# A change to a kernel

A Trainium2 kernel in raw Bass. Each change is traced through the code before it is run; then its result is given, and at the end why.

## The inputs

From the reference program:

~~~python
kernel_name = 'mk_seq_postln_d1_jaxref_r4_b56138'
_drawn_inputs = setup_inputs
def setup_inputs(seed: int=0):
    np.random.seed(seed)
    _w = jnp.asarray
    def _L0_attn_setup():
        import jax, jax.numpy as jnp
        import numpy as np
        import math
        D_MODEL = 512
        NUM_HEADS = 16
        HEAD_DIM = D_MODEL // NUM_HEADS
        key = jax.random.key(seed)
        k_x, k_wqkv, k_bqkv, k_wo, k_bo = jax.random.split(key, 5)
        B, S = (2, 512)
        scale = 1.0 / math.sqrt(D_MODEL)
        return {'x': jax.random.normal(k_x, (B, S, D_MODEL), dtype=jnp.float32), 'w_qkv': jax.random.normal(k_wqkv, (3 * D_MODEL, D_MODEL), dtype=jnp.float32) * scale, 'b_qkv': jax.random.normal(k_bqkv, (3 * D_MODEL,), dtype=jnp.float32) * 0.01, 'w_out': jax.random.normal(k_wo, (D_MODEL, D_MODEL), dtype=jnp.float32) * scale, 'b_out': jax.random.normal(k_bo, (D_MODEL,), dtype=jnp.float32) * 0.01}
    _L0_attn_in = _L0_attn_setup()
    def _L0_ffn_setup():
        import jax, jax.numpy as jnp
        import numpy as np
        ZERO_POINT = 128.0
        def _dequant(wq, scale):
            return (wq.astype(jnp.float32) - ZERO_POINT) * scale[:, None]
        key = jax.random.key(seed)
        ks = jax.random.split(key, 7)
        H, I = (512, 2048)
        B, S = (2, 512)
        hidden_state = jax.random.normal(ks[0], (B, S, H), dtype=jnp.float32)
        gate_w = jax.random.randint(ks[1], (I, H), 0, 64, dtype=jnp.int32)
        up_w = jax.random.randint(ks[2], (I, H), 0, 64, dtype=jnp.int32)
        down_w = jax.random.randint(ks[3], (H, I), 0, 64, dtype=jnp.int32)
        gate_scale = jax.random.uniform(ks[4], (I,), dtype=jnp.float32) * 0.02
        up_scale = jax.random.uniform(ks[5], (I,), dtype=jnp.float32) * 0.02
        down_scale = jax.random.uniform(ks[6], (H,), dtype=jnp.float32) * 0.02
        return {'hidden_state': hidden_state, 'gate_w': gate_w, 'gate_scale': gate_scale, 'up_w': up_w, 'up_scale': up_scale, 'down_w': down_w, 'down_scale': down_scale}
    _L0_ffn_in = _L0_ffn_setup()
    _d = {'L0_attn_x': _L0_attn_in['x'], 'L0_attn_w_qkv': _L0_attn_in['w_qkv'], 'L0_attn_b_qkv': _L0_attn_in['b_qkv'], 'L0_attn_w_out': _L0_attn_in['w_out'], 'L0_attn_b_out': _L0_attn_in['b_out'], 'L0_ffn_gate_w': _L0_ffn_in['gate_w'], 'L0_ffn_gate_scale': _L0_ffn_in['gate_scale'], 'L0_ffn_up_w': _L0_ffn_in['up_w'], 'L0_ffn_up_scale': _L0_ffn_in['up_scale'], 'L0_ffn_down_w': _L0_ffn_in['down_w'], 'L0_ffn_down_scale': _L0_ffn_in['down_scale']}
    _x0 = _d['L0_attn_x']
    _d['L0_attn_x'] = jax.random.normal(jax.random.fold_in(jax.random.key(seed), 1), (4, 512, 512), dtype=_x0.dtype)
    del _x0
    return _d
def setup_inputs(seed=0):
    import zlib
    import numpy as np
    out = dict(_drawn_inputs(seed))
    spreads = {}
    factors = {}
    for name, (base, spread) in spreads.items():
        noise = np.random.default_rng([zlib.crc32(name.encode()), seed]).standard_normal(out[name].shape)
        drawn = base * np.exp(spread * noise) if base else spread * noise
        out[name] = jnp.asarray(drawn.astype(out[name].dtype))
    for name, factor in factors.items():
        out[name] = (out[name] * factor).astype(out[name].dtype)
    return out
~~~

## The kernel

This version passes the check below. Parts that the changes do not touch are left out, as marked.

~~~python
import concourse.bass as bass
from concourse import mybir
from contextlib import ExitStack
from itertools import chain
def postln_block_kernel(nc: bass.Bass, x, w_qkv, b_qkv, w_out, b_out, gate_w, gate_scale, up_w, up_scale,
                        down_w, down_scale, out):
    F32, F32R, I32, U32 = mybir.dt.float32, mybir.dt.float32r, mybir.dt.int32, mybir.dt.uint32
    ALU, ACT = mybir.AluOpType, mybir.ActivationFunctionType
    P = 128
    B, S, D = x.shape
    HD = 32
    H = D // HD
    I = gate_w.shape[0]
    ND = D // P
    NT = S // P
    NI = I // P
    HG = P // HD
    NG = H // HG
    NE = 3 * D
    QH = NT // 2
# ... lines 21 to 28 stand in the diff
    EXACT = 4096
    FLOOR = -3.0e38
    TPR = 4
    NROUND = (NE + D) // (P * TPR)
    STACK = 3 * HD
    STACK_DMAS = 6 * 16
    def tasks_of(hf):
        pairs = [(hf, kb, heads, (QH * hf, QH * hf + 1)) for kb in range(QH * hf + 1) for heads in ((0, 1), (2, 3))]
        return pairs + [(hf, QH * hf + 1, tuple(range(HG)), (QH * hf + 1,))]
    TASKS = tasks_of(0) + tasks_of(1)
# ... lines 39 to 75 stand in the diff
            self.place = {job: before + n for n, job in enumerate(jobs)}
        def bank(self, *job):
            return self.place[job] % 2
        def done(self, *job):
            return self.batches * (PER_BATCH // 2) + self.place[job] // 2 + 1
        def before_it(self, *job):
            return None if self.place[job] < 2 else self.done(*job) - 1
    front_jobs = Jobs(0, FRONT, 0)
    def jobs_of(b, first, ahead):
        if first:
            return Jobs(0, batch_jobs(True, ahead), len(FRONT))
        return Jobs(b - 1, batch_jobs(False, ahead), len(FRONT) + IN_FIRST)
    def jobs_before(b):
        return Jobs(b - 1, batch_jobs(False, True), len(FRONT) + IN_FIRST - PER_BATCH)
    y1_dram = nc.dram_tensor("y1_scratch", (B * S, D), F32, kind="Internal").ap()
# ... lines 91 to 93 left out
    assert NI // TPR == B
# ... lines 95 to 106 left out
    HIDS = NT
    SHIFTS = 4
    TURNS = list(range(9)) + [("y", 0)] + list(range(9, 12)) + [("y", 2)] + list(range(12, NI))
# ... lines 110 to 117 stand in the diff
    with ctx:
        def sb(name, shape, dt=F32, where=ctx):
            return where.enter_context(nc.sbuf_tensor(name, shape, dt))
# ... lines 121 to 125 left out
        x_tok = sb("x_tok", [P, NT, D])
        xT_hi = sb("xT_hi", [P, ND, S], F32R)
        xT_lo = sb("xT_lo", [P, ND, S], F32R)
        z_tok = sb("z_tok", [P, NT, D])
# ... lines 130 to 140 left out
        wT_hi = sb("wT_hi", [P, ND, NE + D], F32R, att)
        wT_lo = sb("wT_lo", [P, ND, NE + D], F32R, att)
# ... lines 143 to 146 left out
        v_tok = sb("v_tok", [P, NT, D], F32, att)
        v_next = sb("v_next", [P, NT, D], F32, att)
        attT_hi = sb("attT_hi", [P, NG, S], F32R, att)
        attT_lo = sb("attT_lo", [P, NG, S], F32R, att)
# ... lines 151 to 193 left out
        bank = [ctx.enter_context(nc.psum_tensor(f"bank{i}", [P, 512], F32)) for i in range(8)]
# ... lines 195 to 209 left out
        pj_full = sem_pair("pj_full")
        pj_drained = sem_pair("pj_drained")
# ... lines 212 to 220 left out
        pv_full = sem("pv_full")
        v_placed = sem("v_placed")
        inv_kept = sem("inv_kept")
        att_hi_done = sem("att_hi_done")
        att_ready = sem("att_ready")
        z_done = sem("z_done")
        stat_done = sem("stat_done")
        mv_done = sem("mv_done")
        var_done = sem("var_done")
        rstd_done = sem("rstd_done")
        y1_done = sem("y1_done")
# ... lines 232 to 263 left out
        def wait_alone(eng, sem, value):
            value = eng.to_reg(value) if not isinstance(value, int) else value
            eng.wait_ge(consts_ready, 1)
            eng.wait_ge(sem, value)
# ... lines 268 to 294 left out
        def _(sp):
# ... lines 296 to 302 left out
            with nc.allow_non_contiguous_dma(reason="a bias per partition"):
                for j in range(HG):
                    sp.dma_start(bias_qk[j:P:HG, :],
                                 b_qkv[0:2 * D].rearrange("(c j d) -> j d c", j=HG, d=HD)[j]).then_inc(bias_loaded, 16)
            sp.dma_start(bias_v[:, :], b_qkv[2 * D:3 * D].partition_broadcast(P)).then_inc(bias_loaded, 16)
# ... lines 308 to 312 left out
            def stack(jobs, b, r):
                wait_alone(sp, pj_drained[jobs.bank("k", r)], jobs.done("k", r))
                if r >= 2:
                    wait_alone(sp, score_full, (b * NG + r - 1) * STEPS)
# ... lines 317 to 320 left out
            stack(front_jobs, 0, 0)
            stack(front_jobs, 0, 1)
            def store_y1(b):
                for t in range(NT):
                    wait_alone(sp, y1_done, b * NT + t + 1)
# ... lines 326 to 330 left out
            def batch(b, first, ahead):
                jobs = jobs_of(b, first, ahead)
                if not first:
                    wait_alone(sp, scanned, b * SCANS)
                if ahead:
                    sp.dma_start(x_tok[:, :, :], of_batch(x_v, b + 1)).then_inc(x_loaded, 16)
                else:
                    sp.wait_ge(y1_stored, 16 * NT)
                    sp.dma_start(x_tok[:, :, :], y1_v[0]).then_inc(x_loaded, 16)
                for g in range(NG):
                    if ("k", g + 2) in jobs.place:
                        stack(jobs, b, g + 2)
                    if g == 1:
# ... lines 344 to 356 stand in the diff
                batch(b, False, True)
            batch(B - 1, False, False)
            def load_piece(m):
# ... lines 360 to 364 left out
            sp.wait_ge(score_full, B * NG * STEPS)
# ... lines 366 to 371 left out
            sp.wait_ge(scanned, B * SCANS)
# ... lines 373 to 375 left out
            store_y1(B - 1)
            sp.wait_ge(y1_stored, 16 * B * NT)
# ... lines 378 to 389 left out
            with sp.Fori(1, B - 1) as b:
                ffn_batch(b, True)
            ffn_batch(B - 1, False)
            store_out(B - 1)
            sp.wait_ge(out_stored, 16 * B * NT)
        @block.gpsimd
        def _(pool):
# ... lines 397 to 403 left out
            nc.gpsimd.affine_select(out=causal[:, S - P:S], in_=causal[:, S - P:S], compare_op=ALU.is_ge, fill=FLOOR,
                                    base=0, pattern=[[-1, P]], channel_multiplier=1).then_inc(consts_ready, 1)
            pool.wait_ge(bias_loaded, 16 * (HG + 2))
# ... lines 407 to 446 stand in the diff
                pool.wait_ge(var2_done, B + t)
                nc.gpsimd.tensor_tensor(ln_rstd[:, t:t + 1], ln_var[:, t:t + 1], half_power[:, t:t + 1],
                                        ALU.pow).then_inc(rstd2_done, 1)
        @block.scalar
        def _(act):
            act.wait_ge(consts_ready, 1)
            nc.scalar.activation(ln_rstd[:, :], half_power[:, :], ACT.Exp).then_inc(pT_evicted[0], 1)
            with act.Fori(0, NROUND // 2) as r:
                for s in range(TPR):
                    act.wait_ge(w_full, r * TPR + s + 1)
                    nc.scalar.activation(by_row(wT_hi, r * (TPR * P) + s * P),
                                         w_bank[s][:, :].rearrange("p (c j d) -> p c j d", c=ND, j=HG),
                                         ACT.Copy).then_inc(w_hi_done, 1)
            act.wait_ge(bias_loaded, 16 * (HG + 2))
            def x_hi(jobs, c):
                act.wait_ge(pj_full[jobs.bank("x", c)], jobs.done("x", c))
                nc.scalar.activation(xT_hi[:, c, :], pj[jobs.bank("x", c)][:, :], ACT.Copy).then_inc(x_hi_done, 1)
            def qk_hi(jobs, b, kind, r):
                n = "qk".index(kind)
                act.wait_ge(pj_full[jobs.bank(kind, r)], jobs.done(kind, r))
# ... lines 467 to 470 left out
                                     bias=bias_qk[:, chunk:chunk + 1]).then_inc(qk_hi_done, 1)
            def exponential(b, v, r):
                g, qb, j = score_at(v, r)
# ... lines 474 to 485 stand in the diff
                    act.wait_ge(att_ready, b * NG + g)
                nc.scalar.activation(attT[:, :], pj[jobs.bank("r", g)][:, :], ACT.Copy).then_inc(inv_kept, 1)
            def att_hi(jobs, b, g):
                act.wait_ge(pj_drained[jobs.bank("r", g)], jobs.done("r", g))
                nc.scalar.activation(attT_hi[:, g, :], attT[:, :], ACT.Copy).then_inc(att_hi_done, 1)
            for c in range(ND):
                x_hi(front_jobs, c)
            for r in range(2):
                if r == 1:
                    with act.Fori(NROUND // 2, NROUND) as r2:
                        for s in range(TPR):
                            act.wait_ge(w_full, r2 * TPR + s + 1)
                            nc.scalar.activation(wT_hi[:, :, bass.ds(r2 * (TPR * P) + s * P, P)],
                                                 w_bank[s][:, :].rearrange("p (c e) -> p c e", c=ND),
                                                 ACT.Copy).then_inc(w_hi_done, 1)
                for n, kind in enumerate("qk"):
# ... lines 502 to 504 left out
                    qk_hi(front_jobs, 0, kind, r)
# ... lines 506 to 515 left out
            def batch(b, first, ahead):
                jobs, over = jobs_of(b, first, ahead), filled(first, ahead)
                for g in range(NG):
                    for s in range(STEPS):
                        v, r = 2 * g + s // PER_HALF, s % PER_HALF
                        at = g * STEPS + s
# ... lines 522 to 527 stand in the diff
                            exponential(b, v + 1, r - 1)
                        if s in TASK_STEPS and TASK_STEPS.index(s) % 2 == 0:
                            evict_task(act, b, g * BLOCKS + TASK_STEPS.index(s),
                                       lambda o, i: nc.scalar.activation(o, i, ACT.Copy))
                        if s == 0 and g > 0:
# ... lines 533 to 546 stand in the diff
                            scan(b, SCAN_STEPS.index(at))
                if not ahead:
                    keep_inverse(jobs, b, NG - 1)
                    att_hi(jobs, b, NG - 1)
                    for n in range(len(SCAN_STEPS), SCANS):
                        scan(b, n)
            batch(0, True, True)
            with act.Fori(1, B - 1) as b:
                batch(b, False, True)
            batch(B - 1, False, False)
            def evict_piece(n, weights):
                act.wait_ge(piece_full, n + 1)
                nc.scalar.activation(piece_place(PIECES[n], weights),
                                     piece_bank[n % 2][:, :].rearrange("p (c e) -> p c e", c=TPR),
                                     ACT.Copy).then_inc(piece_evicted(PIECES[n])[0], 1)
# ... lines 562 to 565 left out
            def hidden_hi(b, i):
                act.wait_ge(hid_done, b * NI + i + 1)
                nc.scalar.activation(hid_hi[:, i % HIDS, :], hid[:, i % 2, :], ACT.Copy).then_inc(hid_hi_done, 1)
            def y_hi(b):
                act.wait_ge(up_full, (b + 1) * NI)
                for c in range(ND):
                    act.wait_ge(yT_kept, b * ND + c + 1)
                    nc.scalar.activation(xT_hi[:, c, :], yT_next[:, c, :], ACT.Copy).then_inc(yT_hi_done, 1)
# ... lines 574 to 592 left out
            def ffn_batch(b, ahead):
                turns = turns_of(ahead)
                for n, i in enumerate(turns):
                    if isinstance(i, tuple):
                        for c in (i[1], i[1] + 1):
                            act.wait_ge(yT_full, (b - 1) * ND + c + 1)
                            nc.scalar.activation(yT_next[:, c, :], (gate_acc, up_acc)[c % 2][n % 2][:, :],
                                                 ACT.Copy).then_inc(yT_kept, 1)
# ... lines 601 to 609 left out
        def _(dve):
            nc.vector.memset(ln_stat[:, :, :], 0.0).then_inc(pT_evicted[1], 1)
            nc.vector.memset(ln_mv[:, :, :], 0.0).then_inc(d_done, 1)
            with dve.Fori(0, NROUND // 2) as r:
                for s in range(TPR):
                    first = r * (TPR * P) + s * P
                    dve.wait_ge(w_hi_done, r * TPR + s + 1)
                    nc.vector.tensor_tensor(by_row(wT_lo, first),
                                            w_bank[s][:, :].rearrange("p (c j d) -> p c j d", c=ND, j=HG),
                                            by_row(wT_hi, first).bitcast(F32), ALU.subtract).then_inc(w_free, 1)
            dve.wait_ge(bias_loaded, 16 * (HG + 2))
            dve.wait_ge(consts_ready, 1)
            def x_lo(jobs, count, c):
                dve.wait_ge(x_hi_done, count + c + 1)
                nc.vector.tensor_tensor(xT_lo[:, c, :], pj[jobs.bank("x", c)][:, :], xT_hi[:, c, :].bitcast(F32),
                                        ALU.subtract).then_inc(pj_drained[jobs.bank("x", c)], 1)
            def qk_lo(jobs, b, kind, r):
# ... lines 627 to 629 left out
                nc.vector.scalar_tensor_tensor(
                    out=(q_lo, k_lo)[n][:, :], in0=pj[jobs.bank(kind, r)][:, :], scalar=bias_qk[:, chunk:chunk + 1],
                    in1=(q_hi, k_hi)[n][:, :].bitcast(F32), op0=ALU.add,
                    op1=ALU.subtract).then_inc(pj_drained[jobs.bank(kind, r)], 1)
            def values(jobs, t):
                dve.wait_ge(pj_full[jobs.bank("v", t)], jobs.done("v", t))
                nc.vector.tensor_tensor(v_next[:, t, :], pj[jobs.bank("v", t)][:, :], bias_v[:, :],
                                        ALU.add).then_inc(pj_drained[jobs.bank("v", t)], 1)
# ... lines 638 to 649 left out
            def normalise(jobs, b, g):
                dve.wait_ge(inv_kept, b * NG + g + 1)
                dve.wait_ge(pv_full, b * NG + g + 1)
                nc.vector.tensor_tensor(attT[:, :], pv_acc[g % 2][:, :], attT[:, :], ALU.mult).then_inc(pj_drained[jobs.bank("r", g)], 1)
# ... lines 654 to 657 left out
            def variance(b, mv, var):
                dve.wait_ge(mv, (b + 1) * NT)
                nc.vector.tensor_scalar(ln_var[:, :], ln_mv[:, :, 1], EPS, None, ALU.add).then_inc(var, 1)
            def apply_norm(b, t, rstd, done):
                dve.wait_ge(rstd, b + 1)
                nc.vector.tensor_scalar(z_tok[:, t, :], z_tok[:, t, :], ln_mv[:, t, 0:1], ln_rstd[:, t:t + 1],
                                        ALU.subtract, ALU.mult).then_inc(done, 1)
# ... lines 665 to 668 left out
            with dve.Fori(NROUND // 2, NROUND) as r:
                for s in range(TPR):
                    col = bass.ds(r * (TPR * P) + s * P, P)
                    dve.wait_ge(w_hi_done, r * TPR + s + 1)
                    nc.vector.tensor_tensor(wT_lo[:, :, col], w_bank[s][:, :].rearrange("p (c e) -> p c e", c=ND),
                                            wT_hi[:, :, col].bitcast(F32), ALU.subtract).then_inc(w_free, 1)
# ... lines 675 to 680 left out
            def outputs(jobs, kind, b, t):
                dve.wait_ge(pj_full[jobs.bank(kind, t)], jobs.done(kind, t))
                if t == 0:
                    dve.wait_ge(res_ready, b + 1)
                nc.vector.tensor_tensor(z_tok[:, t, :], pj[jobs.bank(kind, t)][:, :], z_tok[:, t, :],
                                        ALU.add).then_inc(pj_drained[jobs.bank(kind, t)], 1)
            def output_statistics(jobs, kind, b, t):
                dve.wait_ge(pj_drained[jobs.bank(kind, t)], jobs.done(kind, t))
                statistics(b, t, stat_done, mv_done)
            def shift_piece(m):
                dve.wait_ge(fw_loaded[m % INTS], 16 * (m // INTS + 1))
                if m >= SHIFTS:
                    dve.wait_ge(piece_full, PIECES.index(WEIGHTS[m - SHIFTS]) + 1)
# ... lines 694 to 701 left out
            def batch(b, first, ahead):
                jobs, over = jobs_of(b, first, ahead), filled(first, ahead)
                for g in range(NG):
                    for s in range(STEPS):
                        v, r = 2 * g + s // PER_HALF, s % PER_HALF
                        at = g * STEPS + s
                        take(jobs, b, over.get(at, []))
                        if ahead or v + 1 < HALVES:
                            tile_max(b, v + 1, r)
                        if s in TASK_STEPS and TASK_STEPS.index(s) % 2 == 1:
# ... lines 712 to 730 stand in the diff
                    for m in range(SHIFTS):
                        shift_piece(m)
                    dve.wait_ge(scanned, B * SCANS)
                    nc.vector.tensor_reduce(scan_rows[:, :], scan_sums[:, :], mybir.AxisListType.X, ALU.max).then_inc(scan_rows_done, 1)
                    for t in range(NT):
                        outputs(jobs, "f", b, t)
                        output_statistics(jobs, "f", b, t)
            batch(0, True, True)
            with dve.Fori(1, B - 1) as b:
                batch(b, False, True)
            batch(B - 1, False, False)
# ... lines 742 to 749 left out
            def y_lo(b):
                for c in range(ND):
                    dve.wait_ge(yT_hi_done, b * ND + c + 1)
                    nc.vector.tensor_tensor(xT_lo[:, c, :], yT_next[:, c, :], xT_hi[:, c, :].bitcast(F32),
# ... lines 754 to 800 left out
            for t in range(NT):
# ... lines 802 to 805 left out
                if t > 0:
                    apply_norm(LAST + t - 1, t - 1, rstd2_done, out_done)
            apply_norm(LAST + NT - 1, NT - 1, rstd2_done, out_done)
        @block.tensor
        def _(pe):
            pe.wait_ge(consts_ready, 1)
            def transpose_weights(r):
                for s in range(TPR):
# ... lines 814 to 816 left out
                    for c in range(ND):
                        last = nc.tensor.transpose(w_bank[s][:, c * P:(c + 1) * P], w_stage[r][:, s, c * P:(c + 1) * P],
                                                   ident[:, :])
                    last.then_inc(w_full, 1)
            def bank_for(jobs, *job):
                if jobs.before_it(*job) is not None:
                    pe.wait_ge(pj_drained[jobs.bank(*job)], jobs.before_it(*job))
                return pj[jobs.bank(*job)]
            def transpose_x(jobs, b, c):
                if c == 0:
                    pe.wait_ge(x_loaded, b * 16 + 16)
# ... lines 828 to 850 stand in the diff
                for c in range(ND):
                    for n, (a, w) in enumerate(((xT_hi, wT_hi), (xT_hi, wT_lo), (xT_lo, wT_hi))):
                        last = nc.tensor.matmul(acc[:, :], a[:, c, tok], w[:, c, 2 * D:3 * D], start=c == 0 and n == 0,
                                                stop=c == ND - 1 and n == 2)
                        if c == ND - 1 and n == 2:
                            last.then_inc(pj_full[jobs.bank("v", t)], 1)
                        yield
# ... lines 858 to 867 left out
            def transpose_task(b, g, i):
# ... lines 869 to 876 left out
                for m, (j, qb) in enumerate(blocks):
                    last = nc.tensor.transpose(pT[n % 2][:, m * P:(m + 1) * P], probs[qb][:, j, kb * P:(kb + 1) * P],
                                               ident[:, :])
                last.then_inc(pT_full, 1)
            def weighted_values(jobs, first, b, g, m):
                if m == 0 and not (first and g < 2):
                    old, r = (jobs, g - 2) if g >= 2 else (jobs_before(b), g - 2 + NG)
                    pe.wait_ge(pj_drained[old.bank("r", r)], old.done("r", r))
                hf, kb, _, qbs = TASKS[PRODUCTS[m][0]]
                if g == 0 and kb == qbs[-1] or g == 0 and kb == QH * hf and m != 1:
                    pe.wait_ge(v_placed, b * NT + kb + 1)
                for i in PRODUCTS[m]:
                    n = g * BLOCKS + i
                    pe.wait_ge(pT_evicted[n % 2], b * (NG * BLOCKS // 2) + n // 2 + 2)
                q = slice(qbs[0] * P, (qbs[-1] + 1) * P)
                w = len(qbs) * P
                for j in range(HG):
                    i = next(i for i in PRODUCTS[m] if j in TASKS[i][2])
                    first_col = TASKS[i][2].index(j) * w
                    h = g * HG + j
                    last = nc.tensor.matmul(pv_acc[g % 2][j * HD:(j + 1) * HD, q], v_tok[:, kb, h * HD:(h + 1) * HD],
                                            probsT[:, (g * BLOCKS + i) % SLOTS, first_col:first_col + w],
                                            start=kb == 0, stop=kb == qbs[-1])
                if m == len(PRODUCTS) - 1:
                    last.then_inc(pv_full, 1)
            def transpose_inverse(jobs, b, g):
                acc = bank_for(jobs, "r", g)
                pe.wait_ge(inv_done, b * HALVES + 2 * g + 2)
                for qb in range(NT):
                    last = nc.tensor.transpose(acc[:, qb * P:(qb + 1) * P],
                                               inv_wide[:, qb, :, :].rearrange("p j d -> p (j d)"), ident[:, :])
                last.then_inc(pj_full[jobs.bank("r", g)], 1)
# ... lines 909 to 917 stand in the diff
            pe.wait_ge(w_free, NROUND * TPR)
# ... lines 919 to 925 stand in the diff
                    next(work)
            next(work, None)
            def project_out(jobs, kind, b, t):
                acc = bank_for(jobs, kind, t)
                tok = slice(t * P, (t + 1) * P)
                for c in range(NG):
                    if t == 0:
                        pe.wait_ge(att_ready, b * NG + c + 1)
                    for n, (a, w) in enumerate(((attT_hi, wT_hi), (attT_hi, wT_lo), (attT_lo, wT_hi))):
                        last = nc.tensor.matmul(acc[:, :], a[:, c, tok], w[:, c, NE:NE + D], start=c == 0 and n == 0,
                                                stop=c == NG - 1 and n == 2)
                        if c == NG - 1 and n == 2:
                            last.then_inc(pj_full[jobs.bank(kind, t)], 1)
                        yield
            def batch(b, first, ahead):
# ... lines 941 to 949 stand in the diff
                            scores(b, v + 1, r)
                        if s in TASK_STEPS:
# ... lines 952 to 968 stand in the diff
            batch(0, True, True)
            with pe.Fori(1, B - 1) as b:
                batch(b, False, True)
            batch(B - 1, False, False)
            def ffn(w_gate, w_up, w_down, form):
                last_jobs = jobs_of(B - 1, False, False)
                def transpose_y(b, c, acc):
                    if c == 0:
                        pe.wait_ge(y_loaded, b * 16)
                    for t in range(NT):
                        last = nc.tensor.transpose(acc[:, t * P:(t + 1) * P], x_tok[:, t, c * P:(c + 1) * P], ident[:, :])
                    return last
                def transpose_piece(n):
# ... lines 982 to 984 left out
                    acc = piece_bank[n % 2]
                    if piece[0] == "y":
                        transpose_y(1, piece[1], acc).then_inc(piece_full, 1)
                        return
                    m = WEIGHTS.index(piece)
                    pe.wait_ge(fw_shifted, m + 1)
                    for c in range(TPR):
                        last = nc.tensor.transpose(acc[:, c * P:(c + 1) * P], w_shift[:, m % SHIFTS, c * P:(c + 1) * P],
                                                   ident[:, :])
                    last.then_inc(piece_full, 1)
                def gate_up(b, i, n, arrived):
                    cols = slice(i * P, (i + 1) * P)
                    for kind, w, acc, full in (("g", w_gate, gate_acc, gate_full), ("u", w_up, up_acc, up_full)):
                        if isinstance(b, int) and b == 0:
                            pe.wait_ge(*piece_evicted((kind, i)))
                        for c in range(ND):
# ... lines 1001 to 1003 left out
                            last = nc.tensor.matmul(acc[n][:, :], w[:, c, cols], form(xT_lo[:, c, :]), start=False, stop=c == ND - 1)
                        last.then_inc(full, 1)
# ... lines 1006 to 1010 left out
                def down(b, i):
# ... lines 1012 to 1014 left out
                    for t in range(NT):
                        last = down_block(b, i, t)
                    last.then_inc(down_full, 1)
                for t in range(NT - 2, NT):
                    pe.wait_ge(pj_drained[last_jobs.bank("f", t)], last_jobs.done("f", t))
# ... lines 1020 to 1023 left out
                for i in range(NI):
                    if i >= 1:
                        pe.wait_ge(hid_done, i)
                    gate_up(0, i, 0, lambda c: pe.wait_ge(pj_drained[last_jobs.bank("x", c)], last_jobs.done("x", c)))
# ... lines 1028 to 1038 left out
                def ffn_batch(b, ahead):
                    turns = turns_of(ahead)
                    for n, i in enumerate(turns):
                        if n >= 2:
                            before = turns[n - 2]
                            if isinstance(before, tuple):
                                pe.wait_ge(yT_kept, b * ND + before[1] + 2)
                            else:
                                pe.wait_ge(hid_done, b * NI + before + 1)
# ... lines 1048 to 1064 left out
                for t in range(NT):
                    for i in range(NI - 1 if t < 2 else NI - NT, NI):
                        last = down_block(LAST, i, t)
                    last.then_inc(down_full, 1)
# ... lines 1069 to 1092 left out
~~~

## The check

Each version is built for the chip and then run in the instruction-level simulator with its race detector on. The run must end, and the outputs must be finite and agree with the reference within bounds. A version can fail by a data race, a semaphore race, a deadlock, NaN or inf, wrong values, a read of memory that it has not written, or a refusal by the build. The simulator fills memory that was never written with NaN and refuses most reads of bytes that still belong to an earlier tile.

## Change 1, to the kernel above

~~~diff
--- before.py
+++ after.py
@@ -21,8 +21,6 @@
     HALVES = NG * 2
     PER_HALF = QH * HG
     STEPS = 2 * PER_HALF
-    PLACE_STEPS = [1, 3, 6, 9]
-    X_STEPS = [8, 10, 12, 14]
     SCALE = float(HD) ** -0.5
     EPS = 1e-5
     ZERO_POINT = 128.0
@@ -39,37 +37,51 @@
     BLOCKS = len(TASKS)
     TASK_STEPS = [1, 3, 5, 8, 10, 11, 12, 13, 14, 15]
     PRODUCTS = [(0, 1), (2,), (3, 4), (5, 6), (7, 8), (9,)]
-    PRODUCT_STEPS = [4, 6, 11, 13, 15, STEPS]
+    PRODUCT_STEPS = [5, 7, 12, 14, STEPS, STEPS + 1]
     SLOTS = 4
     FRONT = ([("x", c) for c in range(ND)] + [("q", 0), ("k", 0)] + [("v", t) for t in range(NT)] +
              [("q", 1), ("k", 1)])
+    def yields(job):
+        return NT if job[0] == "x" else 3 * ND
     def filling(first, ahead, g):
-        jobs = [("q", g + 2), ("k", g + 2)] if ahead or g + 2 < NG else []
-        if g == 0 and not first:
-            return jobs + [("o", t) for t in range(NT)], [6] * 8 + [3] * 8
-        if g == NG - 2 and ahead:
-            return jobs + [("v", 0), ("v", 1)], [0, 0] + [4] * 6 + [3] * 8
-        if g == NG - 1 and ahead:
-            return jobs + [("v", 2), ("v", 3)], [4] * 8 + [2] * 8
-        return jobs, [3] * 8 + [0] * 8 if jobs else [0] * STEPS
+        qk = [("q", g + 2), ("k", g + 2)] if ahead or g + 2 < NG else []
+        xs = [("x", c) for c in range(ND)]
+        o = [("o", t) for t in range(NT)]
+        if g == 0:
+            if first:
+                return qk, [0] * 10 + [4] * 6
+            if ahead:
+                return [("v", NT - 1)] + qk + o[:1], [3] * STEPS
+            return [("v", NT - 1)] + qk + o[:2], [3] * 8 + [4, 5] * 4
+        if g == 1:
+            if first:
+                return qk + xs, [0] * 4 + [3] * 8 + [4] * 4
+            early, late = (o[1], o[2]) if ahead else (o[2], o[3])
+            return [early] + qk + xs[:2] + [late] + xs[2:], [3] * 12 + [8, 5, 7, 8]
+        if not ahead:
+            return [], [0] * STEPS
+        if g == 2:
+            before = [] if first else o[3:]
+            return before + qk + [("v", 0)], [3 if before else 0] * 4 + [3] * 12
+        return [("v", 1)] + qk + [("v", 2)], [3] * STEPS
     def filled(first, ahead):
         over = {}
         for g in range(NG):
             jobs, counts = filling(first, ahead, g)
-            for n, job in enumerate(jobs):
-                step = next(s for s in range(STEPS) if sum(counts[:s + 1]) >= 3 * ND * (n + 1))
+            need = 0
+            for job in jobs:
+                need += yields(job)
+                step = next(s for s in range(STEPS) if sum(counts[:s + 1]) >= need)
                 over.setdefault(g * STEPS + step + 1, []).append(job)
+            assert need == sum(counts)
         return over
     def batch_jobs(first, ahead):
         jobs = []
         for g in range(NG):
-            jobs += filling(first, ahead, g)[0]
-            if g == NG - 3:
-                jobs += [("x", c) for c in range(ND)]
-            jobs += [("r", g)]
+            jobs += filling(first, ahead, g)[0] + [("r", g)]
         return jobs if ahead else jobs + [("f", t) for t in range(NT)]
     IN_FIRST, PER_BATCH = len(batch_jobs(True, True)), len(batch_jobs(False, True))
-    assert IN_FIRST % 2 == 0 and PER_BATCH % 2 == 0
+    assert PER_BATCH % 2 == 0
     class Jobs:
         def __init__(self, batches, jobs, before):
             self.batches = batches
@@ -110,8 +122,8 @@
     LAST = B - 1
     PER_SCAN = 2
     SCANS = len(scan_v) * PER_SCAN
-    SCAN_STEPS = [2 * STEPS + 9, 2 * STEPS + 11, 3 * STEPS + 5, 3 * STEPS + 7]
-    LATE_SCAN_STEPS = [2, 4]
+    SCAN_STEPS = [2 * STEPS + 12, 2 * STEPS + 14, 3 * STEPS + 10, 3 * STEPS + 12]
+    LATE_SCAN_STEPS = [8, 10]
     def of_batch(view, b):
         return view[bass.ds(b, 1)].rearrange("o p t d -> (o p) t d")
     ctx = ExitStack()
@@ -344,13 +356,14 @@
                         for c in range(ND - 2, ND):
                             wait_alone(sp, pj_full[jobs.bank("x", c)], jobs.done("x", c))
                         load_scan(b, 0)
+                    if g == 2:
                         if not first:
                             store_y1(b - 1)
-                    if g == 2:
                         load_scan(b, 1)
                         if not first:
                             wait_alone(sp, y1_stored, b * (16 * NT))
                             sp.dma_start(z_tok[:, :, :], of_batch(x_v, b)).then_inc(z_loaded, 16)
+                    if g == NG - 1:
                         load_scan(b, 2)
             batch(0, True, True)
             with sp.Fori(1, B - 1) as b:
@@ -407,40 +420,54 @@
             def root(b, var, rstd):
                 pool.wait_ge(var, b + 1)
                 nc.gpsimd.tensor_tensor(ln_rstd[:, :], ln_var[:, :], half_power[:, :], ALU.pow).then_inc(rstd, 1)
-            def apply_norm(b, t):
-                if t == 0:
-                    root(b, var_done, rstd_done)
-                    wait_alone(pool, rstd_done, b + 1)
+            def apply_norm(t):
                 nc.gpsimd.tensor_scalar(z_tok[:, t, :], z_tok[:, t, :], ln_mv[:, t, 0:1], ln_rstd[:, t:t + 1],
                                         ALU.subtract, ALU.mult).then_inc(y1_done, 1)
             def att_lo(b, g):
                 pool.wait_ge(att_hi_done, b * NG + g + 1)
                 nc.gpsimd.tensor_tensor(attT_lo[:, g, :], attT[:, :], attT_hi[:, g, :].bitcast(F32),
                                         ALU.subtract).then_inc(att_ready, 1)
-            def batch(b, first):
+            def place_values(b, first, t):
+                if not first:
+                    pool.wait_ge(pv_full, b * NG)
+                jobs = front_jobs if first else jobs_of(b, False, True) if t == NT - 1 else jobs_before(b)
+                wait_alone(pool, pj_drained[jobs.bank("v", t)], jobs.done("v", t))
+                nc.gpsimd.tensor_copy(v_tok[:, t, :], v_next[:, t, :]).then_inc(v_placed, 1)
+            def batch(b, first, ahead):
                 for g in range(NG):
+                    if g == 0:
+                        for t in range(NT - 1):
+                            place_values(b, first, t)
                     if g > 0:
                         att_lo(b, g - 1)
                     elif not first:
                         att_lo(b - 1, NG - 1)
-                    if g == 1 and not first:
-                        for t in range(NT):
-                            apply_norm(b - 1, t)
+                    if g == 0:
+                        place_values(b, first, NT - 1)
+                    if g == 2 and not first:
+                        root(b - 1, var_done, rstd_done)
+                        if ahead:
+                            wait_alone(pool, rstd_done, b)
+                            for t in range(NT):
+                                apply_norm(t)
                     if g == NG - 1:
                         pool.wait_ge(z_loaded, b * 16 + 16)
                         for t in range(NT):
                             last = nc.gpsimd.tensor_tensor(z_tok[:, t, :], z_tok[:, t, :], bias_o[:, :], ALU.add)
                         last.then_inc(res_ready, 1)
-            batch(0, True)
-            with pool.Fori(1, B) as b:
-                batch(b, False)
+            batch(0, True, True)
+            with pool.Fori(1, B - 1) as b:
+                batch(b, False, True)
+            batch(B - 1, False, False)
             att_lo(B - 1, NG - 1)
             pool.wait_ge(scan_rows_done, 1)
             nc.gpsimd.tensor_reduce(scan_top[:, :], scan_rows[:, :], mybir.AxisListType.XYZWC, ALU.max).then_inc(scan_top_done, 1)
             pool.wait_ge(scan_top_done, 1)
             nc.gpsimd.tensor_scalar(wide_flag[:, :], scan_top[:, :], 0.0, None, ALU.is_gt).then_inc(scan_done, 1)
+            root(B - 1, var_done, rstd_done)
+            wait_alone(pool, rstd_done, B)
             for t in range(NT):
-                apply_norm(B - 1, t)
+                apply_norm(t)
             with pool.Fori(0, B - 1) as b:
                 root(b, var2_done, rstd2_done)
             for t in range(NT):
@@ -474,12 +501,6 @@
                 act.wait_ge(max_done, (b * HALVES + v) * PER_HALF + r + 1)
                 nc.scalar.activation(probs[qb][:, j, :], probs[qb][:, j, :], ACT.Exp, bias=neg_max[:, qb, j:j + 1],
                                      scale=-1.0, accum_out=row_sum[:, qb, j:j + 1]).then_inc(exp_done, 1)
-            def place_values(b, first, t):
-                if not first:
-                    act.wait_ge(pv_full, b * NG)
-                jobs = front_jobs if first else jobs_before(b)
-                act.wait_ge(pj_drained[jobs.bank("v", t)], jobs.done("v", t))
-                nc.scalar.activation(v_tok[:, t, :], v_next[:, t, :], ACT.Copy).then_inc(v_placed, 1)
             def keep_inverse(jobs, b, g):
                 act.wait_ge(pj_full[jobs.bank("r", g)], jobs.done("r", g))
                 if g > 0 or not isinstance(b, int) or b > 0:
@@ -522,6 +543,8 @@
                         for kind, n in over.get(at, []):
                             if kind in "qk":
                                 qk_hi(jobs, b, kind, n)
+                            if kind == "x":
+                                x_hi(jobs, n)
                         if r == 0:
                             exponential(b, v, PER_HALF - 1)
                         elif ahead or v + 1 < HALVES:
@@ -533,14 +556,10 @@
                             keep_inverse(jobs, b, g - 1)
                         if s == 0 and g == 0 and not first:
                             keep_inverse(jobs_before(b), b - 1, NG - 1)
-                        if s == 2 and g > 0:
+                        if s == 4 and g > 0:
                             att_hi(jobs, b, g - 1)
-                        if s == 2 and g == 0 and not first:
+                        if s == 4 and g == 0 and not first:
                             att_hi(jobs_before(b), b - 1, NG - 1)
-                        if at in PLACE_STEPS:
-                            place_values(b, first, PLACE_STEPS.index(at))
-                        if g == NG - 3 and s in X_STEPS:
-                            x_hi(jobs, X_STEPS.index(s))
                         if at in LATE_SCAN_STEPS and not first:
                             scan(b - 1, len(SCAN_STEPS) + LATE_SCAN_STEPS.index(at))
                         if at in SCAN_STEPS:
@@ -712,19 +731,21 @@
                             evict_task(dve, b, g * BLOCKS + TASK_STEPS.index(s), nc.vector.tensor_copy)
                         if r == 2:
                             inverse_sum(b, v)
-                        if s == 1 and g > 0:
+                        if s == 2 and g > 0:
                             normalise(jobs, b, g - 1)
-                        if s == 1 and g == 0 and not first:
+                        if s == 2 and g == 0 and not first:
                             normalise(jobs_before(b), b - 1, NG - 1)
                         for kind, n in over.get(at, []):
                             if kind in "qk":
                                 qk_lo(jobs, b, kind, n)
+                            if kind == "x":
+                                x_lo(jobs, (b + 1) * ND, n)
                             if kind == "o":
                                 output_statistics(jobs, kind, b - 1, n)
-                        if g == NG - 3 and s - 1 in X_STEPS:
-                            x_lo(jobs, (b + 1) * ND, X_STEPS.index(s - 1))
-                        if g == 1 and s == 1 and not first:
-                            variance(b - 1, mv_done, var_done)
+                            if kind == "o" and n == NT - 1:
+                                variance(b - 1, mv_done, var_done)
+                        if not first and not ahead and g == 2 and 4 <= s < 4 + NT:
+                            apply_norm(b - 1, s - 4, rstd_done, y1_done)
                 take(jobs, b, over.get(NG * STEPS, []))
                 if not ahead:
                     normalise(jobs, b, NG - 1)
@@ -828,23 +849,25 @@
                 acc = bank_for(jobs, "x", c)
                 for t in range(NT):
                     last = nc.tensor.transpose(acc[:, t * P:(t + 1) * P], x_tok[:, t, c * P:(c + 1) * P], ident[:, :])
-                last.then_inc(pj_full[jobs.bank("x", c)], 1)
-            def project(jobs, x_jobs, r):
-                for n, kind in enumerate("qk"):
-                    acc = bank_for(jobs, kind, r)
-                    e = slice(n * D + r % NG * P, n * D + (r % NG + 1) * P)
-                    for c in range(ND):
-                        if x_jobs is not None and n == 0:
-                            pe.wait_ge(pj_drained[x_jobs.bank("x", c)], x_jobs.done("x", c))
-                        first, final = c == 0, c == ND - 1
-                        nc.tensor.matmul(acc[:, :], wT_hi[:, c, e], xT_hi[:, c, :], start=first, stop=False)
-                        yield
-                        nc.tensor.matmul(acc[:, :], wT_hi[:, c, e], xT_lo[:, c, :], start=False, stop=False)
-                        yield
-                        last = nc.tensor.matmul(acc[:, :], wT_lo[:, c, e], xT_hi[:, c, :], start=False, stop=final)
-                        if final:
-                            last.then_inc(pj_full[jobs.bank(kind, r)], 1)
-                        yield
+                    if t == NT - 1:
+                        last.then_inc(pj_full[jobs.bank("x", c)], 1)
+                    yield
+            def project(jobs, x_jobs, kind, r):
+                n = "qk".index(kind)
+                acc = bank_for(jobs, kind, r)
+                e = slice(n * D + r % NG * P, n * D + (r % NG + 1) * P)
+                for c in range(ND):
+                    if x_jobs is not None:
+                        pe.wait_ge(pj_drained[x_jobs.bank("x", c)], x_jobs.done("x", c))
+                    first, final = c == 0, c == ND - 1
+                    nc.tensor.matmul(acc[:, :], wT_hi[:, c, e], xT_hi[:, c, :], start=first, stop=False)
+                    yield
+                    nc.tensor.matmul(acc[:, :], wT_hi[:, c, e], xT_lo[:, c, :], start=False, stop=False)
+                    yield
+                    last = nc.tensor.matmul(acc[:, :], wT_lo[:, c, e], xT_hi[:, c, :], start=False, stop=final)
+                    if final:
+                        last.then_inc(pj_full[jobs.bank(kind, r)], 1)
+                    yield
             def project_values(jobs, t):
                 acc = bank_for(jobs, "v", t)
                 tok = slice(t * P, (t + 1) * P)
@@ -909,9 +932,10 @@
             for r in range(NROUND // 2):
                 transpose_weights(r)
             for c in range(ND):
-                transpose_x(front_jobs, 0, c)
+                for _ in transpose_x(front_jobs, 0, c):
+                    pass
             pe.wait_ge(w_free, NROUND // 2 * TPR)
-            for _ in project(front_jobs, front_jobs, 0):
+            for _ in chain(project(front_jobs, front_jobs, "q", 0), project(front_jobs, None, "k", 0)):
                 pass
             for r in range(NROUND // 2, NROUND):
                 transpose_weights(r)
@@ -919,7 +943,7 @@
             for t in range(NT):
                 for _ in project_values(front_jobs, t):
                     pass
-            work = project(front_jobs, None, 1)
+            work = chain(project(front_jobs, None, "q", 1), project(front_jobs, None, "k", 1))
             for r in range(PER_HALF):
                 scores(0, 0, r)
                 for _ in range(3):
@@ -941,9 +965,10 @@
                 jobs = jobs_of(b, first, ahead)
                 for g in range(NG):
                     spread, counts = filling(first, ahead, g)
-                    work = chain(project(jobs, jobs if g + 2 == NG else None, g + 2) if spread else [],
-                                 *(project_out(jobs, "o", b - 1, t) for kind, t in spread if kind == "o"),
-                                 *(project_values(jobs, t) for kind, t in spread if kind == "v"))
+                    work = chain(*(project(jobs, jobs if (kind, n) == ("q", NG) else None, kind, n) if kind in "qk" else
+                                   transpose_x(jobs, b + 1, n) if kind == "x" else
+                                   project_out(jobs, "o", b - 1, n) if kind == "o" else
+                                   project_values(jobs, n) for kind, n in spread))
                     for s in range(STEPS):
                         v, r = 2 * g + s // PER_HALF, s % PER_HALF
                         if ahead or v + 1 < HALVES:
@@ -952,17 +977,17 @@
                             transpose_task(b, g, TASK_STEPS.index(s))
                         for _ in range(counts[s]):
                             next(work)
-                        if s == 0 and g > 0:
-                            weighted_values(jobs, first, b, g - 1, len(PRODUCTS) - 1)
-                        if s == 0 and g == 0 and not first:
-                            weighted_values(jobs_before(b), False, b - 1, NG - 1, len(PRODUCTS) - 1)
+                        if STEPS + s in PRODUCT_STEPS and g > 0:
+                            weighted_values(jobs, first, b, g - 1, PRODUCT_STEPS.index(STEPS + s))
+                        if STEPS + s in PRODUCT_STEPS and g == 0 and not first:
+                            weighted_values(jobs_before(b), False, b - 1, NG - 1, PRODUCT_STEPS.index(STEPS + s))
                         if s in PRODUCT_STEPS:
                             weighted_values(jobs, first, b, g, PRODUCT_STEPS.index(s))
-                        if g == NG - 3 and s in X_STEPS:
-                            transpose_x(jobs, b + 1, X_STEPS.index(s))
                     transpose_inverse(jobs, b, g)
                 if not ahead:
-                    weighted_values(jobs, first, b, NG - 1, len(PRODUCTS) - 1)
+                    for m in range(len(PRODUCTS)):
+                        if PRODUCT_STEPS[m] >= STEPS:
+                            weighted_values(jobs, first, b, NG - 1, m)
                     for t in range(NT):
                         for _ in project_out(jobs, "f", b, t):
                             pass
~~~

### Trace

1. The diff, hunk by hunk.
 - Constants: `PLACE_STEPS` and `X_STEPS` go.
 - Schedule: `PRODUCT_STEPS` becomes 5, 7, 12, 14, 16, 17. `filling` is rewritten with x jobs inside it. `filled` uses `yields`. `batch_jobs` has only `r` after each filling. The evenness assert on IN_FIRST goes. This touches the order of jobs on the two `pj` banks and the counts of `pj_full` and `pj_drained`.
 - Scans: later `SCAN_STEPS` and `LATE_SCAN_STEPS` (`scanned`).
 - SP: `store_y1` moves to g == 2, `load_scan(b, 2)` to g == 3.
 - Pool: takes over `place_values` (`v_tok`, `v_next`, `v_placed`). `apply_norm` moves to g == 2, and the last batch is peeled.
 - ACT: loses `place_values`, gets `x_hi` through `over`, and runs `att_hi` at s == 4.
 - DVE: `normalise` at s == 2, `x_lo` through `over`, `variance` after o3, and `apply_norm` in the last batch.
 - PE: `transpose_x` and `project` are generators, the front is adapted, and `work` follows the job list. The late products run at s = 0 and 1, and in the tail.

2. Numbers: B = 4, ND = NT = NG = HG = 4, STEPS = 16, PER_HALF = 8, HALVES = 8. An x job yields 4 times, any other job 12 times. Do the sums meet `assert need == sum(counts)`?
 - First batch: g0 24 = 6·4; g1 24+16 = 40 = 24+16; g2 36 = 12·3; g3 48.
 - Ahead: g0 48; g1 64 = 36+8+5+7+8; g2 48; g3 48.
 - Last: g0 60 = 24+36; g1 64; then 0 and 0.
 All agree.

3. Does the odd IN_FIRST break bank parity? FRONT has 12 jobs. The first batch has 3+7+4+5 = 19, and a middle batch has 5+9+5+5 = 24. `jobs_of(b, False, ...)` starts at place 31, on bank 1. Bank 1 has held places 1, 3, ..., 29, which is 15 jobs, and `done` gives 31//2+1 = 16. `jobs_before(1)` starts at 7, so v0 (index 17) is 24, r2 is 25, v1 is 26, v2 is 29 and r3 is 30. In the first batch the same jobs are 12+12, 12+13, 12+14, 12+17 and 12+18. The places match, so only PER_BATCH has to be even.

4. Is `v_tok` safe under the new writer? `place_values` waits `pv_full` at b*NG, whose last increment is product 5 of g3, now at s = 1 of the next g0. Product 0 follows at s = 5 and waits `v_placed`. v3 of batch b is first in g0 and complete after s = 3. DVE writes `v_next[:, 3, :]` at step 4, and Pool places it after `att_lo`. Product 5 at g1 s = 1 waits for the fourth placement. `jobs_of(b, False, True)` in the last batch gives v3 index 0, the same place as the real list. The operands are SBUF on Pool, which is legal. An overwrite of `v_next` comes after PE has waited for the old placement. This closes.

5. When do the jobs of g1 drain, in batch 0? Counts are 0·4, 3·8, 4·4. q3 reaches 12 at s = 7 (step 24) and k3 at s = 11 (step 28). x0, x1, x2 and x3 reach 28, 32, 36 and 40 at s = 12 to 15, hence over-steps 29, 30, 31 and 32. r1 follows x3 and waits for the job two places back, x2, drained at step 31 (g1 s = 15). The scores that DVE needs there are already issued. Batch 0 gets past this point.

6. The same for batch 1, g1: o1, q3, k3, x0, x1, o2, x2, x3, r1. The cumulative requirements are 12, 24, 36, 40, 44, 56, 60, 64. The cumulative counts are 36 after s = 11, then 44, 49, 56, 64. Thus x0 and x1 fall at step 29, o2 at step 31, and both x2 and x3 at step 32, which is g2 s = 0.
 - x1 at s = 12 waits for k3. DVE drains it in s = 12, after a `tile_max` whose scores PE issued before its work.
 - o2 at s = 13 waits for x0, drained in DVE s = 13.
 - x3 at s = 15 waits for o2, drained by `take` at s = 15.
 None of these locks.

7. What does `transpose_inverse(jobs, b, 1)` need? It begins with `bank_for(jobs, "r", g)`. r1 has place 31+13 = 44, bank 0, done = 23, so `pe.wait_ge(pj_drained[0], 22)`. x2 has place 31+11 = 42, bank 0, done = 22. The wait can be met only by `x_lo` of x2.

8. Can DVE reach that `x_lo`? At step 32 DVE runs `take`, then `tile_max(b, v + 1, r)` with v = 4, r = 0, and only afterwards the loop with `if kind == "x": x_lo(...)`. That maximum is of scores(b, 5, 0). PE issues `scores(b, v + 1, r)` for half 5, r = 0 in the g2 s = 0 iteration, which comes after `transpose_inverse(jobs, b, 1)`. The front primes only half 0, and each step then issues exactly one r of half v + 1, so half 5 has not been computed earlier.

9. Could something break this cycle? The bodies of `take` and `tile_max` are left out. A maximum over scores has to follow those scores, and ACT's `max_done` count `(b * HALVES + v) * PER_HALF + r + 1` is per such tile. If `take` drained x jobs itself, the new explicit `x_lo` would drain them twice, so the printed design puts the drain after the maximum. ACT is not the block: its `x_hi` stands before `exponential` at step 32. The Trainium skill's PSUM page ("PSUM — Partial Sum Buffer") describes strict in-order queues for VectorE, and the tensor page says matmuls start and complete in program order. Neither queue can jump its wait. PE waits for x2's drain, DVE for PE's next scores.

10. The other groups, for comparison. Ahead g0: r0 waits for k2, drained at step 12. g2: r2 waits for k4's bank predecessor by place: the list is o3, q4, k4, v0, r2, so k4, at step 44. g3: r3 waits for k5, at step 60. Only g1, where two x jobs end in the final step, puts the needed drain beyond the group boundary. The last batch has the same counts in g1, but batch 1 comes first.

11. SP and the norm, briefly. SP's wait for `scanned` at b*SCANS is met by ACT step 10 of g0, before x is needed at g1 s = 12. `store_y1` in g2 follows o3, whose variance is at step 36, and Pool's root. In the last batch o3 is drained at step 31 and DVE normalises at g2 s = 4 to 7, after Pool's root(b-1). No cycle shows here. The bodies of `load_scan` and `scan` are left out.

12. Weighing: placement, job numbering and the moved stores show no fault in the printed lines. The cycle at the end of g1 in the first looped batch is met on every schedule: PE at `bank_for` for r1, DVE at `tile_max` of step 32. The expected outcome is a hang in batch 1. A race elsewhere would be only a possibility in unseen lines.

Verdict before the run: it deadlocks (chance of passing: 4 in 100).

### Result

The version failed with a data race.

~~~text
RaceCondition: Single-core race (core 0)
READ(attT_lo) without proper synchronization with prior op WRITE(attT_lo) which is Pool instruction #28, but this READ is only synchronized with Pool instructions through #27.
Prior Instruction I-624 :  PL TensorTensor wait:S[att_hi_done]>=R[Pool_tmp_621] out=[dt.float32r@attT_lo_set:[[2048, 128], [1, 512]]] in=[dt.float32@attT_set:[[512, 128], [1, 512]], dt.float32@attT_hi_set:[[2048, 128], [1, 512]]] op=AluOpType.subtract  update:S[att_ready]++1
Current Instruction I-5852 :  PE Matmult out=[dt.float32@bank1_set:[[512, 128], [1, 512]]] in=[dt.float32r@wT_hi_set+1536:[[8192, 128], [1, 512]], dt.float32r@attT_lo_set+256:[[2048, 128], [1, 128]]] start_tensor_calc=False stop_tensor_calc=False tile_size=(128, 128) tile_position=(0, 0) 
  Fi
~~~

## Trying a fix

The message names a PE read of `attT_lo` at column 256, chunk 0, against Pool's looped write of chunk 0, its #28; PE is synchronised through #27. Its tail is cut. The read is `project_out` with t = 2; the write is `att_lo(b, 0)`. The rewritten `filling` leaves o2 at g1 s = 12 to 14 and o3 in g2, while `att_hi(b, 0)` at g1 s = 4 already replaces batch b-1's operands. `attT_hi` has the same fault. A repair must finish every o job first and order ACT behind o3. It must also precede `keep_inverse` at g2, so o3 belongs in early g1. Steps 6 to 9 describe a second fault, behind this one: x2 drains at step 32. Even counts of 4 bring it to step 31.

~~~diff
--- before.py
+++ after.py
@@ -51,17 +51,13 @@
             if first:
                 return qk, [0] * 10 + [4] * 6
-            if ahead:
-                return [("v", NT - 1)] + qk + o[:1], [3] * STEPS
             return [("v", NT - 1)] + qk + o[:2], [3] * 8 + [4, 5] * 4
         if g == 1:
             if first:
                 return qk + xs, [0] * 4 + [3] * 8 + [4] * 4
-            early, late = (o[1], o[2]) if ahead else (o[2], o[3])
-            return [early] + qk + xs[:2] + [late] + xs[2:], [3] * 12 + [8, 5, 7, 8]
+            return o[2:] + qk + xs, [4] * STEPS
         if not ahead:
             return [], [0] * STEPS
         if g == 2:
-            before = [] if first else o[3:]
-            return before + qk + [("v", 0)], [3 if before else 0] * 4 + [3] * 12
+            return qk + [("v", 0)], [0] * 4 + [3] * 12
         return [("v", 1)] + qk + [("v", 2)], [3] * STEPS
     def filled(first, ahead):
@@ -557,5 +553,7 @@
                         if s == 0 and g == 0 and not first:
                             keep_inverse(jobs_before(b), b - 1, NG - 1)
-                        if s == 4 and g > 0:
+                        if s == 8 and g == 1 and not first:
+                            act.wait_ge(pj_full[jobs.bank("o", NT - 1)], jobs.done("o", NT - 1))
+                        if s == (8 if g == 1 else 4) and g > 0:
                             att_hi(jobs, b, g - 1)
                         if s == 4 and g == 0 and not first:
~~~

o3 ends at PE g1 s = 5; ACT waits for it at s = 8 before `att_hi`, and Pool follows through `att_hi_done`. Sums are 60, 64, 36 and 48. A middle batch keeps 24 jobs, and v0, r2 and r3 keep their places. k3 drains at step 28, x0 to x2 at 29 to 31, so r1 can start. The risks are unseen waits in `take`, `transpose_task` and the scans, or another race the first hid; the printed order makes passing more likely. Chance of passing: 73 in 100.

The patched version passed the check.

The pass bears out the race. It does not test the cycle of steps 7 to 9 alone, and the patched version was not run on a chip. The patch cures the fault, but gives up placing o1 in g1 and o3 in g2 in the middle batches. "o2 at g1 s = 12 to 14" is false: x0 and x1 take all eight yields of s = 12, so o2 runs at 13 and 14. "early g1" is not required either: the printed waits ask only that o3, then `att_hi(b, 0)`, come before `keep_inverse` at g2, so late g1 could serve too. Nor must every repair finish the o jobs first: a second copy of `attT_hi` and `attT_lo` would also keep their operands, if there is room for it.

## Why change 1 failed

The rule comes from the message: a read must be synchronised with every earlier write of its bytes. PE waits for `att_ready` only `if t == 0`, and that wait does not hold back a later overwrite. Before the change all four "o" jobs preceded r0 on PE, and r0's drain gated `att_hi`. A chip would be harmed: no semaphore stops o2 and o3 from multiplying the next batch's attention rows.

The trace in hindsight. No step visited the lifetime of `attT_hi` and `attT_lo`. Step 6 asked of o2 only whether banks drain. Step 12 then said "placement, job numbering and the moved stores show no fault", assuming that a moved "o" job still finds its operands. `if s == 4 and g > 0: att_hi(jobs, b, g - 1)` and `a[:, c, tok]` with c from 0 would have shown group 0 overwritten first. Step 12's last sentence, that a race would be only a possibility in unseen lines, was false too: `project_out`, `att_hi` and `att_lo` are all printed.

The cycle of steps 7 to 9 recounts correctly: x2 needs 60 yields, and s = 14 gives only 56. It is likely a second fault, which no run tested alone. Step 12 ranked it wrongly as first: PE issues o2 before `bank_for` for r1. The patched version's counts reach 60 at s = 14, so that cycle is absent.

To carry over. When deferred work on a previous batch is moved later in a software pipeline, list each operand it still reads and find the wait that holds back the next batch's first overwrite, besides checking banks and job counts.
